# A change to a kernel

A Trainium2 kernel in raw Bass. Each change is traced through the code before it is run; then its result is given, and at the end why.

## The inputs

From the reference program:

~~~python
kernel_name = 'mk_gnn_resnorm_d4_gnn_r16_723f54'
~~~

The reference program's inputs, by name, type and shape:

~~~text
x: float32 [6250, 128]
src: int32 [100000]
dst: int32 [100000]
edge_attr_4: float32 [100000, 4]
edge_attr_8: float32 [100000, 8]
edge_weight: float32 [100000]
L0_gnn_l1_Wl: float32 [128, 128]
L0_gnn_l1_bl: float32 [128]
L0_gnn_l1_Wr: float32 [128, 128]
L0_gnn_l1_br: float32 [128]
L0_gnn_l1_att: float32 [128]
L0_gnn_l1_Wres: float32 [128, 128]
L0_gnn_l1_bias: float32 [128]
L0_gnn_l2_Wl: float32 [128, 128]
L0_gnn_l2_bl: float32 [128]
L0_gnn_l2_Wr: float32 [128, 128]
L0_gnn_l2_br: float32 [128]
L0_gnn_l2_att: float32 [128]
L0_gnn_l2_Wres: float32 [128, 128]
L0_gnn_l2_bias: float32 [128]
L1_gnn_W1: float32 [257, 128]
L1_gnn_b1: float32 [128]
L1_gnn_W2: float32 [128, 128]
L1_gnn_b2: float32 [128]
L1_gnn_U1: float32 [256, 128]
L1_gnn_c1: float32 [128]
L1_gnn_U2: float32 [128, 128]
L1_gnn_c2: float32 [128]
L2_gnn_W1_s: float32 [32, 32]
L2_gnn_W1_v: float32 [32, 32]
L2_gnn_mW0: float32 [8, 64]
L2_gnn_mb0: float32 [64]
L2_gnn_mW1: float32 [64, 64]
L2_gnn_mb1: float32 [64]
L2_gnn_mW2: float32 [64, 128]
L2_gnn_mb2: float32 [128]
L2_gnn_W2_s: float32 [64, 64]
L2_gnn_W2_v: float32 [64, 32]
L2_gnn_Ws_s: float32 [32, 32]
L2_gnn_Ws_v: float32 [32, 32]
L3_gnn_W1_w: float32 [128, 128]
L3_gnn_W1_b: float32 [128]
~~~

## The kernel

This version passes the check below. Parts that the changes do not touch are left out, as marked.

~~~python
from contextlib import ExitStack
import concourse.bass as bass
from concourse import mybir
P = 128
NODES = 6250
EDGES = 100000
D = 128
WINDOWS = -(-NODES // P)
NPAD = WINDOWS * P
GROUP = 4
UNROLL = 8
STEP = GROUP * UNROLL
BLOCKS = 7
TABLE = BLOCKS * P
TILES_B = -(-(EDGES // P + WINDOWS + 1) // STEP) * STEP
TILES_A = -(-(EDGES // P + 2 * WINDOWS + 1) // STEP) * STEP
# ... lines 17 to 28 left out
AX = mybir.AxisListType
assert TILES_A <= TABLE and NBATCH * BATCH == WINDOWS and COUNT_P * 800 == EDGES
def wait(eng, sem, value):
    if isinstance(value, int) and value <= 0:
        return
    eng.wait_ge(sem, value)
def uses(q, r, ring):
    return r * (UNROLL // ring) + q // ring
def run_groups(eng, groups, stages):
    last = max(lag for lag, _ in stages)
    def peeled(g):
        for lag, f in stages:
            if 0 <= g - lag < groups:
                f(g - lag, (g - lag) % UNROLL, (g - lag) // UNROLL)
    head = 2 * UNROLL
    for g in range(head):
        peeled(g)
    with eng.Fori(head // UNROLL, groups // UNROLL) as r:
        for q in range(UNROLL):
            for lag, f in stages:
                back = (lag - q + UNROLL - 1) // UNROLL if lag > q else 0
                f(r * UNROLL + (q - lag), (q - lag) % UNROLL, r - back)
    for g in range(groups, groups + last):
        peeled(g)
# ... lines 53 to 65 left out
def allocate(nc, ctx, t):
    def sb(name, shape, dt=F32):
        return ctx.enter_context(nc.sbuf_tensor(name, shape, dt))
    def dram(name, shape, dt=F32):
        return nc.dram_tensor(name, shape, dt, kind="Internal").ap()
# ... lines 71 to 76 left out
    t.offsets = {n: sb(f"offsets_{n}", [P, BLOCKS], I32) for n in ("A", "B", "Bprev", "ew", "ea4", "ea8")}
# ... lines 78 to 80 left out
    t.same = {x: sb(f"same_{x}", [P, TABLE]) for x in "AB"}
# ... lines 82 to 114 left out
def prepare_schedule(nc, t, x, src, dst, edge_weight, edge_attr_4, edge_attr_8):
    with nc.cleanup_on_exit(), ExitStack() as ctx:
        def sem(name):
            return nc.alloc_semaphore("ps" + "_" + name)
        def sb(name, shape, dt=F32):
            return ctx.enter_context(nc.sbuf_tensor("ps_" + name, shape, dt))
# ... lines 121 to 157 left out
        with nc.Block() as block:
# ... lines 159 to 203 left out
            def _(dve):
# ... lines 205 to 210 left out
                step(dve.tensor_scalar(t.ident[:, :], t.iota_f[:, :], t.iota_p[:, :], None, ALU.is_equal))
# ... lines 212 to 227 left out
                step(dve.memset(tile0["B"][:, 0:1], 0.0))
                step(dve.tensor_tensor_scan(tile0["B"][:, 1:], t.ones[:, 0:WINDOWS], tiles[:, :], 0.0, ALU.mult, ALU.add))
                step(dve.tensor_tensor(tile0["A"][:, :], tile0["B"][:, :], t.iota_f[:, 0:WINDOWS + 1], ALU.add))
                step(dve.scalar_tensor_tensor(out=shift["B"][:, :], in0=tiles[:, :], scalar=-float(P), in1=count[:, :],
                                              op0=ALU.mult, op1=ALU.add))
                step(dve.tensor_scalar(shift["A"][:, :], shift["B"][:, :], -float(P), None, ALU.add))
                step(dve.tensor_scalar(shift["A"][:, WINDOWS - 1:], shift["A"][:, WINDOWS - 1:], float(P), None, ALU.add))
                for k in "AB":
                    step(dve.tensor_scalar(last_f[k][:, :], tile0[k][:, 1:], -1.0, 0.0, ALU.add, ALU.max))
                    step(dve.tensor_copy(t.last_tile[k][:, :], last_f[k][:, :]))
                    for b in range(BLOCKS):
# ... lines 239 to 243 left out
                        if k == "A":
                            step(dve.tensor_scalar(junk[:, 0:WINDOWS], tile0["A"][:, 0:WINDOWS], tile, 0.0, ALU.is_equal, ALU.add,
# ... lines 246 to 249 left out
                    if k == "B":
                        step(dve.tensor_scalar(t.start["B"][:, :], pos[:, :], float(EDGE0), None, ALU.add))
# ... lines 252 to 259 left out
                step(dve.tensor_scalar(edge_f[:, :], t.start["B"][:, :], -1.0, None, ALU.add))
                step(dve.tensor_copy(t.offsets["Bprev"][:, :], edge_f[:, :]))
                for name, k in (("ew", 1), ("ea4", 4), ("ea8", 8)):
                    step(dve.tensor_scalar(edge_f[:, :], t.start["B"][:, :], -float(EDGE0), float(k), ALU.add, ALU.mult))
                    step(dve.tensor_copy(t.offsets[name][:, :], edge_f[:, :]))
def prepare_tables(nc, t):
    with nc.cleanup_on_exit(), ExitStack() as ctx:
        def sem(name):
            return nc.alloc_semaphore("pt" + "_" + name)
        def sb(name, shape, dt=F32):
            return ctx.enter_context(nc.sbuf_tensor("pt_" + name, shape, dt))
        src_i = {k: sb(f"src_i_{k}", [P, BLOCKS, P], I32) for k in "AB"}
        src_f = {k: sb(f"src_f_{k}", [P, BLOCKS, P]) for k in "AB"}
        width = {"A": P, "B": P + 2}
# ... lines 274 to 306 left out
        def gather(pool, out, source, name, b):
            return pool.indirect_dma_start(
                out=out, out_offset=None, in_=source.rearrange("(n o) -> n o", o=1),
                in_offset=bass.IndirectOffsetOnAxis(ap=t.offsets[name][:, b:b + 1], axis=0))
        with nc.Block() as block:
# ... lines 312 to 336 left out
            def _(dve):
# ... lines 338 to 346 left out
                f = dst_f["B"]
                step(dve.tensor_tensor(seg[:, :, :], f[:, :, 1:P + 1], f[:, :, 0:P], ALU.not_equal))
                step(dve.tensor_scalar(seg[:, :, :], seg[:, :, :], -BIG, None, ALU.mult))
                step(dve.tensor_tensor(last[:, :, :], f[:, :, 1:P + 1], f[:, :, 2:P + 2], ALU.is_equal))
                step(dve.scalar_tensor_tensor(out=last[:, :, :].rearrange("p b e -> p (b e)"), in0=last[:, :, :].rearrange("p b e -> p (b e)"),
                                              scalar=float(FAR), in1=rel["B"][:, :, :].rearrange("p b e -> p (b e)"), op0=ALU.mult, op1=ALU.add))
                dve.engine_nop().then_inc(s_ready, 1)
                dve.wait_ge(s_wrow, 64)
                for k in "AB":
                    step(dve.memset(t.same[k][:, 0:1], 0.0))
                    step(dve.tensor_tensor(t.same[k][:, 1:], wrow[k][:, 1:], wrow[k][:, 0:TABLE - 1], ALU.is_equal))
                step(dve.tensor_scalar(t.newwin[:, :], t.same["A"][:, :], -1.0, BIG, ALU.add, ALU.mult))
# ... lines 359 to 370 left out
def gather_rows(pool, t, sched, groups, table, width, slots, rows, s_rows_used, used_per_group, s_index, s_gathered, s_tick):
    def stage(g, q, r):
        wait(pool, s_gathered[q], 16 * GROUP * r)
        wait(pool, s_rows_used, (g - UNROLL + 1) * used_per_group)
        pool.sem_inc(s_tick, 1)
        pool.tensor_copy(slots[:, q, :], t.src[sched][:, bass.ds(g * GROUP, GROUP)]).then_inc(s_index, 1)
        wait(pool, s_index, g + 1)
        pool.sem_inc(s_tick, 1)
        for j in range(GROUP):
            pool.indirect_dma_start(out=rows[:, q, j, 0:width], out_offset=None, in_=table,
                                    in_offset=bass.IndirectOffsetOnAxis(ap=slots[:, q, j:j + 1], axis=0)).then_inc(s_gathered[q], 16)
    run_groups(pool, groups, [(0, stage)])
def load_windows(nc, sp, t, sched, g, table, out, sem):
    _, windows = nc.values_load_multi_w_load_instructions(
        t.window_row[sched][0:1, bass.ds(g * GROUP, GROUP)], engines=[mybir.EngineType.SP], min_val=0, max_val=WINDOWS - 1)
    for j in range(GROUP):
        sp.dma_start(out[:, j, :], table.rearrange("(w p) d -> w p d", p=P)[bass.ds(windows[j], 1)]
# ... lines 388 to 390 left out
def load_last(nc, sp, t, sched, b, slab, out, sem):
# ... lines 392 to 394 left out
    for w in range(BATCH):
        sp.dma_start(out[:, w, :], slab[bass.ds(tiles[w], 1)].rearrange("w p d -> p (w d)")).then_inc(sem, 16)
# ... lines 397 to 402 left out
        def sb(name, shape, dt=F32):
            return ctx.enter_context(nc.sbuf_tensor(f"an{layer}_" + name, shape, dt))
# ... lines 405 to 409 left out
        acc = sb("acc", [P, 2, BATCH, D + 1])
# ... lines 411 to 498 left out
                last.then_inc(s_wturn, 1)
                pe.wait_ge(s_wt, 1)
                for b in range(NBATCH):
                    p = b % 2
                    if layer == 0:
                        pe.wait_ge(s_in[p], 16 * (b // 2 + 1))
                    else:
                        pe.wait_ge(s_h, b + 1)
                    wait(pe, s_ht, b)
                    for w in range(BATCH):
                        last = pe.transpose(turned[:, w // 4, (w % 4) * P:(w % 4 + 1) * P], H[:, p, w, :], t.ident[:, :])
                    last.then_inc(s_turn, 1)
                    pe.wait_ge(s_ht, b + 1)
                    for w in range(BATCH):
                        n = b * BATCH + w
                        wait(pe, s_o, n - 3)
                        pe.matmul(prod[:, n % 4, 0:3 * P], HT[:, w, :], WT[:, :, :].rearrange("k m n -> k (m n)"),
                                  start=True, stop=True).then_inc(s_prod, 1)
def attention_sweep(nc, t, layer, att):
    groups = TILES_A // GROUP
    C = D + 1
    with nc.cleanup_on_exit(), ExitStack() as ctx:
        def sem(name):
            return nc.alloc_semaphore(f"as{layer}" + "_" + name)
        def sb(name, shape, dt=F32):
            return ctx.enter_context(nc.sbuf_tensor(f"as{layer}_" + name, shape, dt))
        def ps(name, shape):
            return ctx.enter_context(nc.psum_tensor(f"as{layer}_" + name, shape, F32))
        slots = sb("slots", [P, UNROLL, GROUP], I32)
        rows = sb("rows", [P, UNROLL, GROUP, C + 1])
        xr = sb("xr", [P, 4, GROUP, C])
        dst_row = sb("dst_row", [P, 4, GROUP * P])
        hot_t = sb("hot_t", [P, 4, GROUP, P])
        outside = sb("outside", [P, 2, GROUP, P])
        relu = sb("relu", [P, 2, GROUP, P])
        att_row = sb("att_row", [P, P])
        part = sb("part", [P, 2, GROUP])
        score = sb("score", [P, 4, GROUP])
# ... lines 537 to 543 stand in the diff
        score_row = ps("score_row", [P, GROUP, P])
        edge_max = ps("edge_max", [P, 512])
        total = ps("total", [P, 2, 512])
        s_att = sem("s_att")
        s_init = sem("s_init")
        s_tick = sem("s_tick")
        s_index = sem("s_index")
        s_pace = sem("s_pace")
        s_gathered = [sem(f"s_gathered{q}") for q in range(UNROLL)]
        s_window = [sem(f"s_window{q}") for q in range(4)]
        s_hot = sem("s_hot")
        s_z = sem("s_z")
        s_relu = sem("s_relu")
        s_outside = sem("s_outside")
        s_part = sem("s_part")
        s_score = sem("s_score")
        s_row = sem("s_row")
        s_tmax = sem("s_tmax")
        s_max = sem("s_max")
        s_emax = sem("s_emax")
        s_sub = sem("s_sub")
        s_args = sem("s_args")
        s_exps = sem("s_exps")
        s_weight = sem("s_weight")
        s_total = sem("s_total")
        s_acc = sem("s_acc")
        s_stored = [sem(f"s_stored{q}") for q in range(4)]
        def pair(ap, h):
            return ap[:, h, 0:2 * C]
        with nc.Block() as block:
            @block.gpsimd
            def _(pool):
                gather_rows(pool, t, "A", groups, t.xl[layer], C, slots, rows, s_total, 1, s_index, s_gathered, s_tick)
            @block.sync
            def _(sp):
                sp.dma_start(att_row[:, :], row(att)).then_inc(s_att, 16)
                def stage(g, q, r):
                    wait(sp, s_z, g - 3)
                    wait(sp, s_hot, g - 3)
                    load_windows(nc, sp, t, "A", g, t.xr[layer], xr[:, q % 4], s_window[q % 4])
                    sp.dma_start(dst_row[:, q % 4, :], t.dst_rows["A"].rearrange("(g j) e -> g (j e)", j=GROUP)[bass.ds(g, 1)]
                                 .to_broadcast([P, GROUP * P])).then_inc(s_window[q % 4], 16)
                run_groups(sp, groups, [(0, stage)])
                for q in range(4):
                    sp.wait_ge(s_stored[q], 16 * groups // 4)
            @block.scalar
            def _(act):
                def store(g, q, r):
                    wait(act, s_acc, GROUP * (g + 1))
                    act.dma_start(t.slab_att[layer][bass.ds(g * GROUP, GROUP)].rearrange("j p c -> p j c"), acc[:, q % 4]).then_inc(s_stored[q % 4], 16)
                def relu_z(g, q, r):
                    wait(act, s_z, g + 1)
                    wait(act, s_score, g - 1)
                    act.activation(relu[:, q % 2].rearrange("p (h j) d -> p h j d", h=2),
                                   z[:, q % 2, :, 0:2 * C].rearrange("p h (j c) -> p h j c", c=C)[:, :, :, 1:], ACT.Relu).then_inc(s_relu, 1)
                def outside_t(g, q, r):
                    wait(act, s_hot, g + 1)
                    wait(act, s_max, g - 1)
# ... lines 602 to 616 stand in the diff
                                         start=True, stop=True)
                    last.then_inc(s_emax, 1)
                def z_g(g, q, r):
                    wait(pe, s_gathered[q], 16 * GROUP * (r + 1))
                    wait(pe, s_window[q % 4], 16 * (GROUP + 1) * (uses(q, r, 4) + 1))
                    wait(pe, s_hot, g + 1)
                    wait(pe, s_relu, g - 1)
                    wait(pe, s_score, g - 1)
                    for h in range(2):
                        pe.matmul(pair(z[:, q % 2], h), t.ident[:, :], rows[:, q, 2 * h:2 * h + 2, 0:C], start=True, stop=False,
                                  skip_group_check=True)
                        for j in (2 * h, 2 * h + 1):
                            c = (j % 2) * C
                            last = pe.matmul(z[:, q % 2, h, c:c + C], hot_t[:, q % 4, j, :], xr[:, q % 4, j, :], start=False, stop=True,
                                             skip_group_check=True)
                    last.then_inc(s_z, 1)
                def total_g(g, q, r):
                    wait(pe, s_weight, g + 1)
                    wait(pe, s_acc, GROUP * g)
                    for j in range(GROUP):
                        last = pe.matmul(total[:, j // 2, (j % 2) * C:(j % 2 + 1) * C], weight[:, q % 2, j, :], rows[:, q, j, 1:C + 1],
                                         start=True, stop=True)
                    last.then_inc(s_total, 1)
                def score_row_g(g, q, r):
                    wait(pe, s_score, g + 1)
                    wait(pe, s_max, g)
                    for j in range(GROUP):
# ... lines 644 to 650 stand in the diff
                dve.memset(run_max[:, 0:1], -BIG)
                dve.memset(acc[:, 3, GROUP - 1, :], 0.0).then_inc(s_init, 1)
                dve.wait_ge(s_init, 1)
                dve.wait_ge(s_att, 16)
                dve.tensor_scalar(att_row[:, :], att_row[:, :], 0.8, None, ALU.mult).then_inc(s_init, 1)
                dve.wait_ge(s_init, 2)
                def max_g(g, q, r):
                    wait(dve, s_row, g + 1)
                    wait(dve, s_outside, g + 1)
                    dve.sem_inc(s_pace, 1)
                    for j in range(GROUP):
                        last = dve.tensor_tensor_reduce(outside[:, q % 2, j, :], score_row[:, j, :], outside[:, q % 2, j, :], 1.0, -BIG,
                                                        ALU.add, ALU.max, tile_max[:, q % 2, j:j + 1])
                    last.then_inc(s_tmax, 1)
                    wait(dve, s_tmax, g + 1)
                    dve.tensor_tensor_scan(run_max[:, bass.ds(g * GROUP + 1, GROUP)], t.newwin[:, bass.ds(g * GROUP, GROUP)],
                                           tile_max[:, q % 2, :], run_max[:, bass.ds(g * GROUP, 1)], ALU.add, ALU.max).then_inc(s_max, 1)
                def hot_g(g, q, r):
                    wait(dve, s_window[q % 4], 16 * (GROUP + 1) * (uses(q, r, 4) + 1))
                    wait(dve, s_emax, g - 3)
                    dve.tensor_scalar(hot_t[:, q % 4].rearrange("p j e -> p (j e)"), dst_row[:, q % 4, :], t.iota_p[:, :], None,
                                      ALU.is_equal).then_inc(s_hot, 1)
                def weight_g(g, q, r):
                    wait(dve, s_exps, g + 1)
# ... lines 675 to 681 stand in the diff
                    for j in range(GROUP):
                        last = dve.tensor_tensor_reduce(relu[:, q % 2, j, :], relu[:, q % 2, j, :], att_row[:, :], 1.0, 0.0,
                                                        ALU.mult, ALU.add, part[:, q % 2, j:j + 1])
                    last.then_inc(s_part, 1)
                    wait(dve, s_part, g + 1)
                    wait(dve, s_row, g - 3)
                    dve.tensor_tensor(score[:, q % 4, :].rearrange("p (h j) -> p h j", h=2), part[:, q % 2, :].rearrange("p (h j) -> p h j", h=2),
                                      z[:, q % 2, :, 0:2 * C].rearrange("p h (j c) -> p h j c", c=C)[:, :, :, 0],
                                      ALU.add).then_inc(s_score, 1)
                def args_g(g, q, r):
                    wait(dve, s_exps, g - 1)
                    wait(dve, s_max, g + 1)
                    dve.tensor_tensor(args[:, q % 2, GROUP:], run_max[:, bass.ds(g * GROUP, GROUP)], t.newwin[:, bass.ds(g * GROUP, GROUP)],
                                      ALU.add)
                    wait(dve, s_emax, g + 1)
                    dve.tensor_tensor(args[:, q % 2, 0:GROUP], score[:, q % 4, :], edge_max[:, (q % 2) * GROUP:(q % 2 + 1) * GROUP],
                                      ALU.subtract).then_inc(s_sub, 1)
                    wait(dve, s_sub, g + 1)
                    dve.tensor_scalar(args[:, q % 2, 0:GROUP], args[:, q % 2, 0:GROUP], 0.0, None, ALU.min)
                    dve.tensor_tensor(args[:, q % 2, GROUP:], args[:, q % 2, GROUP:], run_max[:, bass.ds(g * GROUP + 1, GROUP)],
                                      ALU.subtract).then_inc(s_args, 1)
                def acc_g(g, q, r):
                    wait(dve, s_total, g + 1)
                    wait(dve, s_stored[q % 4], 16 * uses(q, r, 4))
# ... lines 706 to 714 stand in the diff
    step(dve.tensor_scalar(mean, mean, 1.0 / D, None, ALU.mult))
    step(dve.tensor_tensor(y, y, bcast_last(mean, D), ALU.subtract))
    step(dve.tensor_tensor(square, y, y, ALU.mult))
    step(dve.tensor_reduce(var, square, AX.X, ALU.add))
    dve.tensor_scalar(var, var, 1.0 / D, EPS, ALU.mult, ALU.add).then_inc(s_var, 1)
    dve.wait_ge(s_sd, n)
    inverse_root(dve, step, var, dev, inv, tmp)
    step(dve.tensor_tensor(y, y, bcast_last(inv, D), ALU.mult))
def inverse_root(dve, step, value, root, inv, tmp):
    step(dve.reciprocal(inv, root))
    step(dve.tensor_tensor(tmp, inv, inv, ALU.mult))
    step(dve.tensor_tensor(tmp, tmp, value, ALU.mult))
    step(dve.tensor_scalar(tmp, tmp, -0.5, 1.5, ALU.mult, ALU.add))
    step(dve.tensor_tensor(inv, inv, tmp, ALU.mult))
def turn_batch(pe, t, bank, source):
    for w in range(BATCH):
        last = pe.transpose(bank[:, w // 4, (w % 4) * P:(w % 4 + 1) * P], source[:, w, :], t.ident[:, :])
    return last
def copy_batch(act, out, bank):
    act.activation(out[:, 0:4, :], bank[:, 0, :].rearrange("p (w n) -> p w n", w=4), ACT.Copy)
    return act.activation(out[:, 4:7, :], bank[:, 1, 0:3 * P].rearrange("p (w n) -> p w n", w=3), ACT.Copy)
def max_nodes(nc, t, W1, b1):
    with nc.cleanup_on_exit(), ExitStack() as ctx:
        def sem(name):
            return nc.alloc_semaphore("mn_" + name)
        def sb(name, shape, dt=F32):
            return ctx.enter_context(nc.sbuf_tensor("mn_" + name, shape, dt))
        W = sb("W", [P, 2, P])
        bias = sb("bias", [P, P])
        acc = sb("acc", [P, 2, BATCH, D + 1])
        res = sb("res", [P, 2, BATCH, D])
        x = sb("x", [P, 2, BATCH, D])
        y = sb("y", [P, 2, BATCH, D])
        square = sb("square", [P, BATCH, D])
        rec = sb("rec", [P, BATCH])
        stats = sb("stats", [P, 5, BATCH])
        yT = sb("yT", [P, BATCH, P])
# ... lines 752 to 818 left out
                    act.activation(stats[:, 2, :], stats[:, 1, :], ACT.Sqrt).then_inc(s_sd, 1)
                    act.wait_ge(s_turn, b + 1)
                    wait(act, s_prod, b * BATCH)
                    copy_batch(act, yT, turned).then_inc(s_yt, 1)
            @block.tensor
            def _(pe):
                pe.wait_ge(s_w, 32)
                for b in range(NBATCH):
                    pe.wait_ge(s_y, b + 1)
                    wait(pe, s_yt, b)
                    turn_batch(pe, t, turned, y[:, b % 2]).then_inc(s_turn, 1)
                    pe.wait_ge(s_yt, b + 1)
                    for w in range(BATCH):
                        n = b * BATCH + w
                        wait(pe, s_o, n - 3)
                        pe.matmul(prod[:, n % 4, 0:2 * D], yT[:, w, :], W[:, :, :].rearrange("p k n -> p (k n)"),
                                  start=True, stop=True).then_inc(s_prod, 1)
def max_sweep(nc, t, W1, W2):
    groups = TILES_B // GROUP
    E = GROUP * P
    with nc.cleanup_on_exit(), ExitStack() as ctx:
        def sem(name):
            return nc.alloc_semaphore("ms_" + name)
        def sb(name, shape, dt=F32):
            return ctx.enter_context(nc.sbuf_tensor("ms_" + name, shape, dt))
        def ps(name, shape):
            return ctx.enter_context(nc.psum_tensor("ms_" + name, shape, F32))
        slots = sb("slots", [P, UNROLL, GROUP], I32)
        rows = sb("rows", [P, UNROLL, GROUP, D])
        hb = sb("hb", [P, 4, GROUP, D])
        dst_row = sb("dst_row", [P, 4, E])
        seg_row = sb("seg_row", [P, 4, E])
        ew_row = sb("ew_row", [1, 4, E])
        W1c = sb("W1c", [1, D])
        W2_sb = sb("W2", [P, D])
        hot_t = sb("hot_t", [P, 2, GROUP, P])
        hidden_sb = sb("hidden", [P, 2, E])
# ... lines 856 to 862 stand in the diff
        turned = ps("turned", [P, 2, E])
        total = ps("total", [P, 2, GROUP, P])
        s_w = sem("s_w")
        s_init = sem("s_init")
        s_tick = sem("s_tick")
        s_index = sem("s_index")
        s_gathered = [sem(f"s_gathered{q}") for q in range(UNROLL)]
        s_window = [sem(f"s_window{q}") for q in range(4)]
        s_hot = sem("s_hot")
        s_degree = sem("s_degree")
        s_hidden = sem("s_hidden")
        s_relu = sem("s_relu")
        s_message = sem("s_message")
        s_running = sem("s_running")
        s_turned = sem("s_turned")
        s_edge = sem("s_edge")
        s_pick = sem("s_pick")
        s_total = sem("s_total")
        s_acc = sem("s_acc")
        s_summed = sem("s_summed")
        s_stored = [sem(f"s_stored{q}") for q in range(4)]
        LOADS = GROUP + 3
        with nc.Block() as block:
            @block.gpsimd
            def _(pool):
                gather_rows(pool, t, "B", groups, t.ha, D, slots, rows, s_hidden, 1, s_index, s_gathered, s_tick)
            @block.sync
            def _(sp):
                sp.dma_start(W1c[:, :], W1[2 * D:2 * D + 1, :]).then_inc(s_w, 16)
                sp.dma_start(W2_sb[:, :], W2).then_inc(s_w, 16)
                def stage(g, q, r):
                    k = q % 4
                    wait(sp, s_hidden, g - 3)
                    wait(sp, s_hot, g - 3)
                    wait(sp, s_running, g - 3)
                    load_windows(nc, sp, t, "B", g, t.hb, hb[:, k], s_window[k])
                    for out, table in ((dst_row, t.dst_rows["B"]), (seg_row, t.seg_rows)):
                        sp.dma_start(out[:, k, :], table.rearrange("(g j) e -> g (j e)", j=GROUP)[bass.ds(g, 1)]
                                     .to_broadcast([P, E])).then_inc(s_window[k], 16)
                    sp.dma_start(ew_row[:, k, :], t.ew_rows.rearrange("(g j) e -> g (j e)", j=GROUP)[bass.ds(g, 1)]).then_inc(s_window[k], 16)
                run_groups(sp, groups, [(0, stage)])
                for q in range(4):
                    sp.wait_ge(s_stored[q], 16 * groups // 4)
            @block.scalar
            def _(act):
                def store(g, q, r):
                    wait(act, s_acc, GROUP * (g + 1))
                    wait(act, s_summed, g + 1)
                    act.dma_start(t.slab_max[bass.ds(g * GROUP, GROUP)].rearrange("j p c -> p j c"), acc[:, q % 4]).then_inc(s_stored[q % 4], 16)
                def relu_g(g, q, r):
                    wait(act, s_hidden, g + 1)
                    wait(act, s_message, g - 1)
                    act.activation(hidden_sb[:, q % 2, :], hidden[:, q % 2, :], ACT.Relu).then_inc(s_relu, 1)
                def edge_g(g, q, r):
# ... lines 917 to 923 stand in the diff
                def message_g(g, q, r):
                    wait(pe, s_relu, g + 1)
                    wait(pe, s_running, g - 1)
                    pe.matmul(message[:, q % 2, :], W2_sb[:, :], hidden_sb[:, q % 2, :], start=True, stop=True).then_inc(s_message, 1)
                def hidden_g(g, q, r):
                    wait(pe, s_gathered[q], 16 * GROUP * (r + 1))
                    wait(pe, s_window[q % 4], 16 * LOADS * (uses(q, r, 4) + 1))
                    wait(pe, s_hot, g + 1)
                    wait(pe, s_relu, g - 1)
                    pe.matmul(hidden[:, q % 2, :], W1c[:, :], ew_row[:, q % 4, :], start=True, stop=False, skip_group_check=True)
                    for j in range(GROUP):
                        out = hidden[:, q % 2, j * P:(j + 1) * P]
                        pe.matmul(out, rows[:, q, j, :], t.ident[:, :], start=False, stop=False, skip_group_check=True)
                        last = pe.matmul(out, hb[:, q % 4, j, :], hot_t[:, q % 2, j, :], start=False, stop=True, skip_group_check=True)
                    last.then_inc(s_hidden, 1)
                def turn_g(g, q, r):
                    wait(pe, s_running, g + 1)
                    wait(pe, s_edge, g - 1)
                    for j in range(GROUP):
                        last = pe.transpose(turned[:, q % 2, j * P:(j + 1) * P], running[:, q % 2, j * P:(j + 1) * P], t.ident[:, :])
                    last.then_inc(s_turned, 1)
                def total_g(g, q, r):
                    wait(pe, s_pick, g + 1)
                    wait(pe, s_edge, g + 1)
                    wait(pe, s_acc, GROUP * (g - 1))
# ... lines 949 to 955 stand in the diff
                dve.memset(acc[:, 3, GROUP - 1, :], 0.0).then_inc(s_init, 1)
                dve.wait_ge(s_init, 1)
                def hot_g(g, q, r):
                    wait(dve, s_window[q % 4], 16 * LOADS * (uses(q, r, 4) + 1))
                    wait(dve, s_hidden, g - 1)
# ... lines 961 to 967 stand in the diff
                    wait(dve, s_running, g)
                    dve.tensor_tensor_scan(running[:, q % 2, :], seg_row[:, q % 4, :], message[:, q % 2, :],
                                           running[:, (q - 1) % 2, E - 1:E], ALU.add, ALU.max).then_inc(s_running, 1)
                def pick_g(g, q, r):
                    wait(dve, s_total, g - 1)
                    for j in range(GROUP):
                        last = dve.tensor_scalar(pick[:, q % 2, j, :], t.iota_f[:, :], t.lastrel[:, bass.ds(g * GROUP + j, 1)],
                                                 None, ALU.is_equal)
                    last.then_inc(s_pick, 1)
                def degree_g(g, q, r):
# ... lines 978 to 984 stand in the diff
                    wait(dve, s_stored[q % 4], 16 * uses(q, r, 4))
                    for j in range(GROUP):
                        before = acc[:, q % 4, j - 1, 0:D] if j else acc[:, (q - 1) % 4, GROUP - 1, 0:D]
# ... lines 988 to 994 stand in the diff
        def sem(name):
            return nc.alloc_semaphore("un_" + name)
        def sb(name, shape, dt=F32):
            return ctx.enter_context(nc.sbuf_tensor("un_" + name, shape, dt))
        U1_sb = sb("U1", [P, 2, D])
        U2_sb = sb("U2", [P, D])
        c1_col = sb("c1_col", [P, 1])
        c2_row = sb("c2_row", [P, D])
        b2_row = sb("b2_row", [P, D])
        WP = sb("WP", [P, 2, D])
        acc = sb("acc", [P, 2, BATCH, D + 1])
        x1 = sb("x1", [P, 2, BATCH, D])
        agg = sb("agg", [P, BATCH, D])
        deg = sb("deg", [P, 4, BATCH])
        has = sb("has", [P, BATCH])
        inT = sb("inT", [P, 2, BATCH, P])
        hidT = sb("hidT", [P, BATCH, P])
        y = sb("y", [P, 2, BATCH, D])
        square = sb("square", [P, BATCH, D])
        stats = sb("stats", [P, 5, BATCH])
        yT = sb("yT", [P, BATCH, P])
        O = sb("O", [P, 2, BATCH, 2 * D])
        left = ctx.enter_context(nc.psum_tensor("un_left", [P, 4, 512], F32))
        right = ctx.enter_context(nc.psum_tensor("un_right", [P, 4, 512], F32))
        s_zero = sem("s_zero")
        s_w = sem("s_w")
        s_scaled = sem("s_scaled")
        s_in = [sem(f"s_in{p}") for p in range(2)]
        s_dve = sem("s_dve")
        s_deg = sem("s_deg")
        s_root = sem("s_root")
        s_agg = sem("s_agg")
        s_turn = sem("s_turn")
        s_int = sem("s_int")
        s_hid = sem("s_hid")
        s_hidt = sem("s_hidt")
        s_upd = sem("s_upd")
# ... lines 1032 to 1042 left out
        with nc.Block() as block:
# ... lines 1044 to 1047 left out
            def _(sp):
# ... lines 1049 to 1059 left out
                def load(b):
                    p = b % 2
                    wait(sp, s_used, b - 1)
                    load_last(nc, sp, t, "B", b, t.slab_max, acc[:, p], s_in[p])
# ... lines 1064 to 1155 left out
def equi_sweep(nc, t, mW0, mb0, mW1, mb1, mW2, mb2):
    groups = TILES_B // GROUP
# ... lines 1158 to 1161 left out
    with nc.cleanup_on_exit(), ExitStack() as ctx:
        def sem(name):
            return nc.alloc_semaphore("es_" + name)
        def sb(name, shape, dt=F32):
            return ctx.enter_context(nc.sbuf_tensor("es_" + name, shape, dt))
        def ps(name, shape):
            return ctx.enter_context(nc.psum_tensor("es_" + name, shape, F32))
        slots = sb("slots", [P, UNROLL, GROUP], I32)
        rows = sb("rows", [P, UNROLL, GROUP, D])
# ... lines 1171 to 1185 left out
        acc = sb("acc", [P, 4, GROUP, M])
# ... lines 1187 to 1197 left out
        s_gathered = [sem(f"s_gathered{q}") for q in range(UNROLL)]
# ... lines 1199 to 1213 left out
        s_acc = sem("s_acc")
        s_stored = [sem(f"s_stored{q}") for q in range(4)]
        with nc.Block() as block:
            @block.gpsimd
            def _(pool):
                pool.memset(W0[:, :, :], 0.0).then_inc(s_zero, 1)
                gather_rows(pool, t, "B", groups, t.sv, D, slots, rows, s_msg, 1, s_index, s_gathered, s_tick)
            @block.sync
            def _(sp):
# ... lines 1223 to 1230 left out
                def store(g, q, r):
                    wait(sp, s_acc, GROUP * (g + 1))
                    sp.dma_start(t.slab_equi[bass.ds(g * GROUP, GROUP)].rearrange("j p c -> p j c"), acc[:, q % 4]).then_inc(s_stored[q % 4], 16)
                run_groups(sp, groups, [(0, store)])
                for q in range(4):
                    sp.wait_ge(s_stored[q], 16 * groups // 4)
            @block.scalar
            def _(act):
                act.wait_ge(s_w, 16 * 9)
                act.wait_ge(s_init, 1)
                def radial_g(g, q, r):
                    wait(act, s_turned, g - 1)
                    act.activation(radial[:, q % 2], t.ea8[:, bass.ds(g * GROUP, GROUP), :], ACT.Copy).then_inc(s_radial, 1)
# ... lines 1244 to 1255 left out
                def scaled_g(g, q, r):
                    wait(act, s_gathered[q], 16 * GROUP * (r + 1))
                    wait(act, s_msg, g - 1)
                    for j in range(GROUP):
                        last = act.activation(scaled[:, q % 2, j, :], rows[:, q, j, :], ACT.Copy,
                                              scale=t.ea4[:, bass.ds(g * GROUP + j, 1), 0])
                    last.then_inc(s_scaled, 1)
                run_groups(act, groups, [(3, hid1_g), (0, radial_g), (1, radial_t_g), (2, hid0_g), (3, scaled_g)])
            @block.tensor
            def _(pe):
                pe.wait_ge(s_w, 16 * 9)
                pe.wait_ge(s_init, 1)
                def turn_g(g, q, r):
# ... lines 1269 to 1289 left out
                def total_g(g, q, r):
                    wait(pe, s_pick, g + 1)
                    wait(pe, s_msg, g + 1)
                    wait(pe, s_acc, GROUP * g)
# ... lines 1294 to 1296 left out
                run_groups(pe, groups, [(0, turn_g), (1, h0_g), (2, h1_g), (3, weights_g), (4, total_g)])
            @block.vector
            def _(dve):
# ... lines 1300 to 1302 left out
                def pick_g(g, q, r):
                    wait(dve, s_total, g - 1)
                    for j in range(GROUP):
                        last = dve.tensor_scalar(pick[:, q % 2, j, :], t.iota_f[:, :], t.dstrel["B"][:, bass.ds(g * GROUP + j, 1)],
                                                 None, ALU.is_equal)
# ... lines 1308 to 1310 left out
                def msg_g(g, q, r):
                    k = q % 2
                    sh = t.ea4[:, bass.ds(g * GROUP, GROUP), 1:4].unsqueeze(3).to_broadcast([P, GROUP, 3, U])
# ... lines 1314 to 1334 left out
                def acc_g(g, q, r):
                    wait(dve, s_total, g + 1)
                    wait(dve, s_stored[q % 4], 16 * uses(q, r, 4))
                    for j in range(GROUP):
                        before = acc[:, q % 4, j - 1, :] if j else acc[:, (q - 1) % 4, GROUP - 1, :]
                        wait(dve, s_acc, g * GROUP + j)
                        dve.scalar_tensor_tensor(out=acc[:, q % 4, j, :], in0=before, scalar=t.same["B"][:, bass.ds(g * GROUP + j, 1)],
                                                 in1=total[:, j, :], op0=ALU.mult, op1=ALU.add).then_inc(s_acc, 1)
                run_groups(dve, groups, [(3, pick_g), (3, msg_g), (4, acc_g)])
def equi_nodes(nc, t, W2_s, W2_v):
# ... lines 1345 to 1347 left out
    with nc.cleanup_on_exit(), ExitStack() as ctx:
        def sem(name):
            return nc.alloc_semaphore("en_" + name)
        def sb(name, shape, dt=F32):
            return ctx.enter_context(nc.sbuf_tensor("en_" + name, shape, dt))
        WB = sb("WB", [P, 2, 5 * U])
        acc = sb("acc", [P, 2, BATCH, 2 * D])
# ... lines 1355 to 1383 left out
        with nc.Block() as block:
# ... lines 1385 to 1388 left out
            def _(sp):
# ... lines 1390 to 1394 left out
                def load(b):
# ... lines 1396 to 1398 left out
                    load_last(nc, sp, t, "B", b, t.slab_equi, acc[:, p], s_in[p])
# ... lines 1400 to 1473 left out
def norm_sweep(nc, t):
    groups = TILES_B // GROUP
    C = D + 1
    with nc.cleanup_on_exit(), ExitStack() as ctx:
        def sem(name):
            return nc.alloc_semaphore("ns_" + name)
        def sb(name, shape, dt=F32):
            return ctx.enter_context(nc.sbuf_tensor("ns_" + name, shape, dt))
        slots = sb("slots", [P, UNROLL, GROUP], I32)
        rows = sb("rows", [P, UNROLL, GROUP, C])
        pick = sb("pick", [P, 2, GROUP, P])
        acc = sb("acc", [P, 4, GROUP, C])
# ... lines 1486 to 1489 left out
        s_gathered = [sem(f"s_gathered{q}") for q in range(UNROLL)]
        s_pick = sem("s_pick")
        s_total = sem("s_total")
        s_acc = sem("s_acc")
        s_stored = [sem(f"s_stored{q}") for q in range(4)]
        with nc.Block() as block:
            @block.gpsimd
            def _(pool):
                gather_rows(pool, t, "B", groups, t.xd, C, slots, rows, s_total, 1, s_index, s_gathered, s_tick)
            @block.sync
            def _(sp):
                def store(g, q, r):
                    wait(sp, s_acc, GROUP * (g + 1))
                    sp.dma_start(t.slab_norm[bass.ds(g * GROUP, GROUP)].rearrange("j p c -> p j c"), acc[:, q % 4]).then_inc(s_stored[q % 4], 16)
                run_groups(sp, groups, [(0, store)])
                for q in range(4):
                    sp.wait_ge(s_stored[q], 16 * groups // 4)
            @block.tensor
            def _(pe):
                def total_g(g, q, r):
                    wait(pe, s_gathered[q], 16 * GROUP * (r + 1))
                    wait(pe, s_pick, g + 1)
                    wait(pe, s_acc, GROUP * (g - 1))
# ... lines 1513 to 1516 left out
                run_groups(pe, groups, [(0, total_g)])
            @block.vector
            def _(dve):
                dve.memset(acc[:, 3, GROUP - 1, :], 0.0).then_inc(s_init, 1)
                dve.wait_ge(s_init, 1)
                def pick_g(g, q, r):
                    wait(dve, s_total, g - 1)
                    for j in range(GROUP):
                        last = dve.tensor_scalar(pick[:, q % 2, j, :], t.iota_f[:, :], t.dstrel["B"][:, bass.ds(g * GROUP + j, 1)],
                                                 None, ALU.is_equal)
                    last.then_inc(s_pick, 1)
                def acc_g(g, q, r):
                    wait(dve, s_total, g + 1)
                    wait(dve, s_stored[q % 4], 16 * uses(q, r, 4))
                    for j in range(GROUP):
                        before = acc[:, q % 4, j - 1, :] if j else acc[:, (q - 1) % 4, GROUP - 1, :]
                        wait(dve, s_acc, g * GROUP + j)
                        dve.scalar_tensor_tensor(out=acc[:, q % 4, j, :], in0=before, scalar=t.same["B"][:, bass.ds(g * GROUP + j, 1)],
                                                 in1=total[:, q % 2, j // 2, (j % 2) * C:(j % 2 + 1) * C], op0=ALU.mult,
                                                 op1=ALU.add).then_inc(s_acc, 1)
                run_groups(dve, groups, [(0, pick_g), (1, acc_g)])
def norm_nodes(nc, t, W1_w, W1_b, out):
    C = D + 1
    with nc.cleanup_on_exit(), ExitStack() as ctx:
        def sem(name):
            return nc.alloc_semaphore("nn_" + name)
        def sb(name, shape, dt=F32):
            return ctx.enter_context(nc.sbuf_tensor("nn_" + name, shape, dt))
# ... lines 1545 to 1547 left out
        acc = sb("acc", [P, 2, BATCH, C])
# ... lines 1549 to 1572 left out
        with nc.Block() as block:
            @block.sync
            def _(sp):
                sp.dma_start(W[:, :], W1_w).then_inc(s_w, 16)
                sp.dma_start(bias[:, :], row(W1_b)).then_inc(s_w, 16)
                def load(b):
                    p = b % 2
                    wait(sp, s_used, b - 1)
                    load_last(nc, sp, t, "B", b, t.slab_norm, acc[:, p], s_in[p])
# ... lines 1582 to 1669 left out
def kernel(**inputs):
# ... lines 1671 to 1675 left out
    arrays, args = {}, {}
    for name in _INS:
        a = _np.ascontiguousarray(inputs[name])
        arrays[f"in_{name}_dram"] = a
        args[name] = nc.dram_tensor(f"in_{name}_dram", a.shape, _mybir.dt.from_np(a.dtype), kind="ExternalInput").ap()
# ... lines 1681 to 1684 left out
    graph_layers(nc, args, *outs)
# ... lines 1686 to 1688 left out
~~~

## The check

Each version is built for the chip and then run in the instruction-level simulator with its race detector on. The run must end, and the outputs must be finite and agree with the reference within bounds. A version can fail by a data race, a semaphore race, a deadlock, NaN or inf, wrong values, a read of memory that it has not written, or a refusal by the build. The simulator fills memory that was never written with NaN and refuses most reads of bytes that still belong to an earlier tile.

## Change 1, to the kernel above

~~~diff
--- before.py
+++ after.py
@@ -537,7 +537,7 @@
         tile_max = sb("tile_max", [P, 2, GROUP])
         run_max = sb("run_max", [P, TILES_A + 1])
         args = sb("args", [P, 2, 2 * GROUP])
-        exps = sb("exps", [P, 2, 2 * GROUP])
+        exps = sb("exps", [P, 4, 2 * GROUP])
         weight = sb("weight", [P, 2, GROUP, P])
         acc = sb("acc", [P, 4, GROUP, C])
         z = ps("z", [P, 2, 2, 512])
@@ -602,15 +602,15 @@
                     act.activation(outside[:, q % 2], hot_t[:, q % 4], ACT.Copy, scale=BIG, bias=-BIG).then_inc(s_outside, 1)
                 def exps_g(g, q, r):
                     wait(act, s_args, g + 1)
-                    wait(act, s_acc, GROUP * (g - 1))
-                    act.activation(exps[:, q % 2, :], args[:, q % 2, :], ACT.Exp).then_inc(s_exps, 1)
-                run_groups(act, groups, [(4, store), (0, relu_z), (0, outside_t), (2, exps_g)])
+                    wait(act, s_acc, GROUP * (g - 3))
+                    act.activation(exps[:, q % 4, :], args[:, q % 2, :], ACT.Exp).then_inc(s_exps, 1)
+                run_groups(act, groups, [(7, store), (1, relu_z), (2, outside_t), (4, exps_g)])
             @block.tensor
             def _(pe):
                 pe.wait_ge(s_init, 1)
                 def edge_max_g(g, q, r):
                     wait(pe, s_max, g + 1)
-                    wait(pe, s_sub, g - 1)
+                    wait(pe, s_sub, g)
                     for j in range(GROUP):
                         o = (q % 2) * GROUP + j
                         last = pe.matmul(edge_max[:, o:o + 1], hot_t[:, q % 4, j, :], run_max[:, bass.ds(g * GROUP + (j + 1), 1)],
@@ -644,7 +644,7 @@
                         last = pe.matmul(score_row[:, j, :], score[:, q % 4, j:j + 1].to_broadcast([P, P]), t.ident[:, :],
                                          start=True, stop=True)
                     last.then_inc(s_row, 1)
-                run_groups(pe, groups, [(2, edge_max_g), (0, z_g), (3, total_g), (1, score_row_g)])
+                run_groups(pe, groups, [(1, z_g), (2, score_row_g), (3, edge_max_g), (5, total_g)])
             @block.vector
             def _(dve):
                 dve.memset(rows[:, :, :, C:C + 1], 1.0)
@@ -675,7 +675,7 @@
                     wait(dve, s_total, g - 1)
                     for j in range(GROUP):
                         last = dve.tensor_scalar(weight[:, q % 2, j, :], t.iota_f[:, :], t.dstrel["A"][:, bass.ds(g * GROUP + j, 1)],
-                                                 exps[:, q % 2, j:j + 1], ALU.is_equal, ALU.mult)
+                                                 exps[:, q % 4, j:j + 1], ALU.is_equal, ALU.mult)
                     last.then_inc(s_weight, 1)
                 def score_g(g, q, r):
                     wait(dve, s_relu, g + 1)
@@ -706,9 +706,9 @@
                     for j in range(GROUP):
                         before = acc[:, q % 4, j - 1, :] if j else acc[:, (q - 1) % 4, GROUP - 1, :]
                         wait(dve, s_acc, g * GROUP + j)
-                        dve.scalar_tensor_tensor(out=acc[:, q % 4, j, :], in0=before, scalar=exps[:, q % 2, GROUP + j:GROUP + j + 1],
+                        dve.scalar_tensor_tensor(out=acc[:, q % 4, j, :], in0=before, scalar=exps[:, q % 4, GROUP + j:GROUP + j + 1],
                                                  in1=total[:, j // 2, (j % 2) * C:(j % 2 + 1) * C], op0=ALU.mult, op1=ALU.add).then_inc(s_acc, 1)
-                run_groups(dve, groups, [(2, max_g), (0, hot_g), (3, weight_g), (1, score_g), (2, args_g), (3, acc_g)])
+                run_groups(dve, groups, [(3, max_g), (4, args_g), (5, weight_g), (0, hot_g), (6, acc_g), (1, score_g)])
 def normalise(dve, step, y, stats, square, s_var, s_sd, n):
     mean, var, dev, inv, tmp = (stats[:, i, :] for i in range(5))
     step(dve.tensor_reduce(mean, y, AX.X, ALU.add))
@@ -856,7 +856,7 @@
         running = sb("running", [P, 2, E])
         edge_major = sb("edge_major", [P, 2, GROUP, P])
         pick = sb("pick", [P, 2, GROUP, P])
-        degree = sb("degree", [P, 2, GROUP])
+        degree = sb("degree", [P, UNROLL, GROUP])
         acc = sb("acc", [P, 4, GROUP, D + 1])
         hidden = ps("hidden_ps", [P, 2, E])
         message = ps("message", [P, 2, E])
@@ -917,7 +917,7 @@
                     wait(act, s_turned, g + 1)
                     wait(act, s_total, g - 1)
                     act.activation(edge_major[:, q % 2].rearrange("p j e -> p (j e)"), turned[:, q % 2, :], ACT.Copy).then_inc(s_edge, 1)
-                run_groups(act, groups, [(4, store), (0, relu_g), (2, edge_g)])
+                run_groups(act, groups, [(6, store), (1, relu_g), (4, edge_g)])
             @block.tensor
             def _(pe):
                 pe.wait_ge(s_w, 32)
@@ -949,7 +949,7 @@
                     for j in range(GROUP):
                         last = pe.matmul(total[:, q % 2, j, :], pick[:, q % 2, j, :], edge_major[:, q % 2, j, :], start=True, stop=True)
                     last.then_inc(s_total, 1)
-                run_groups(pe, groups, [(1, message_g), (0, hidden_g), (2, turn_g), (3, total_g)])
+                run_groups(pe, groups, [(1, hidden_g), (2, message_g), (4, turn_g), (5, total_g)])
             @block.vector
             def _(dve):
                 dve.memset(running[:, 1, E - 1:E], 0.0)
@@ -961,7 +961,8 @@
                     dve.tensor_scalar(hot_t[:, q % 2].rearrange("p j e -> p (j e)"), dst_row[:, q % 4, :], t.iota_p[:, :], None,
                                       ALU.is_equal).then_inc(s_hot, 1)
                     wait(dve, s_hot, g + 1)
-                    dve.tensor_reduce(degree[:, q % 2, :], hot_t[:, q % 2], AX.X, ALU.add).then_inc(s_degree, 1)
+                    wait(dve, s_summed, g - 7)
+                    dve.tensor_reduce(degree[:, q, :], hot_t[:, q % 2], AX.X, ALU.add).then_inc(s_degree, 1)
                 def running_g(g, q, r):
                     wait(dve, s_message, g + 1)
                     wait(dve, s_turned, g - 1)
@@ -978,7 +979,7 @@
                     wait(dve, s_stored[q % 4], 16 * uses(q, r, 4))
                     wait(dve, s_degree, g + 1)
                     wait(dve, s_summed, g)
-                    dve.tensor_tensor_scan(acc[:, q % 4, :, D], t.same["B"][:, bass.ds(g * GROUP, GROUP)], degree[:, q % 2, :],
+                    dve.tensor_tensor_scan(acc[:, q % 4, :, D], t.same["B"][:, bass.ds(g * GROUP, GROUP)], degree[:, q, :],
                                            acc[:, (q - 1) % 4, GROUP - 1, D:], ALU.mult, ALU.add).then_inc(s_summed, 1)
                 def acc_g(g, q, r):
                     wait(dve, s_total, g + 1)
@@ -988,7 +989,7 @@
                         wait(dve, s_acc, g * GROUP + j)
                         dve.scalar_tensor_tensor(out=acc[:, q % 4, j, 0:D], in0=before, scalar=t.same["B"][:, bass.ds(g * GROUP + j, 1)],
                                                  in1=total[:, q % 2, j, :], op0=ALU.mult, op1=ALU.add).then_inc(s_acc, 1)
-                run_groups(dve, groups, [(0, hot_g), (1, running_g), (1, degree_g), (2, pick_g), (3, acc_g)])
+                run_groups(dve, groups, [(3, running_g), (0, hot_g), (6, degree_g), (4, pick_g), (6, acc_g)])
 def update_nodes(nc, t, b2, U1, c1, U2, c2, W1_s, W1_v, Ws_s, Ws_v):
     inv = 1.0 / 32 ** 0.5
     with nc.cleanup_on_exit(), ExitStack() as ctx:
~~~

### Trace

1. Hunks in diff order.
   - `exps` goes from 2 to 4 slots.
   - `exps_g` writes slot `q % 4` and waits `GROUP * (g - 3)`. ACT lags become store 7, relu_z 1, outside_t 2, exps_g 4.
   - `edge_max_g` waits `s_sub, g` instead of `g - 1`.
   - PE lags become z 1, score_row 2, edge_max 3, total 5.
   - `weight_g` and attention `acc_g` read `exps[:, q % 4]`.
   - DVE order becomes max 3, args 4, weight 5, hot 0, acc 6, score 1.
   - max_sweep: `degree` goes from 2 to 8 slots. ACT lags are store 6, relu 1, edge 4; PE lags are hidden 1, message 2, turn 4, total 5.
   - `hot_g` gains `wait(dve, s_summed, g - 7)` and writes `degree[:, q, :]`; `degree_g` reads the same index.
   - max_sweep DVE order becomes running 3, hot 0, degree 6, pick 4, acc 6.

2. Loop arithmetic. TILES_A: 781 + 98 + 1 = 880, rounded to 896, so 224 groups. TILES_B: 781 + 49 + 1 = 831, rounded to 832, so 208 groups. Both divide by 8. The peeled head has 16 trips, more than the largest lag, 7. In the loop at r = 2, q = 0, lag 7: `back` = (7 + 7) // 8 = 1, giving g = 9, slot 1, r = 1, and 8·1 + 1 = 9. The tail runs `last` further trips per engine, so ACT handles store(223) at trip 230. Every wait value is positive in the loop; the smallest is `g - 7` = 9 for hot(16).

3. Can the attention engines lock? At trip i, DVE starts with max(i-3), which needs score_row(i-3) and outside(i-3), both from trip i-1. args(i-4) needs edge_max(i-4), PE trip i-1, and exps(i-6). weight(i-5) needs exps(i-5), ACT trip i-1. hot(i) needs `s_emax` i-3, hence edge_max(i-4), PE trip i-1. acc(i-6) needs total(i-6), PE trip i-1, and store(i-10). score(i-1) needs relu(i-1), ACT trip i, which needs z(i-1), PE trip i.
   z(i-1) needs hot(i-1), from DVE trip i-1. ACT's leading store(i-7) needs acc(i-7), also DVE trip i-1. score therefore has no path back to itself.

4. Rest of PE trip i: score_row(i-2) needs score(i-2), trip i-1, and max(i-3), first on DVE in trip i. edge_max(i-3) needs max(i-3) and args(i-4), which needs edge_max(i-4), trip i-1. total(i-5) needs weight(i-5), and acc(i-6) in DVE trip i. Those need no PE work of trip i. ACT's exps(i-4) needs args(i-4) of the same DVE trip and acc(i-8). SP(i) needs z(i-4) and hot(i-4); Pool(i) needs total(i-8), PE trip i-3. No cycle; the shorter first and last trips only drop nodes.

5. Is the new `exps` ring guarded? exps(8) writes slot 0, last filled by exps(4). Its wait is 4·5 = 20, reached when acc(4)'s fourth increment lands (16 + 4). weight(4), the other reader, precedes acc(4): acc waits `s_total`, whose total(4) waited `s_weight`. Both readers index `q % 4`. The early waits of 0 or less belong to unused slots.

6. Is the `edge_max` bank safe? PE writes `edge_max[:, o:o + 1]` while DVE subtracts from the same 2 KiB bank; both halves of the `q % 2` split lie in it. The Trainium skill's PSUM page says two engines on one bank and quadrant collide even at disjoint columns.
   Now max(g) is issued before args(g-1), so `s_max` g+1 alone would let edge_max(g) run beside the subtract of g-1. For g = 5, `s_sub` must be 5, reached when args(4)'s subtract completes. args(5) then waits `s_emax` 6. The hunk's stronger wait closes this collision.

7. Other attention rings, with the longer distances.
   - `score`, 4 slots: score(g) at DVE trip g+1 overwrites g-4. args(g-4) ran at trip g and waited `s_sub` g-3 after its read; score_row(g-4) is covered by `s_row` g-3.
   - `hot_t`, 4 slots: edge_max(g-4) is covered by `s_emax` g-3, with z(g-4) before it on PE; outside(g-4) is covered by max(g-4)'s `s_outside` wait at DVE trip g-1.
   - `z`: `s_relu` and `s_score` at g-1 release both readers of g-2. `relu` and `outside` are held by `s_score` and `s_max` at g-1.
   - `args`: `s_exps` g-1 covers exps(g-2). `weight`: `s_total` g-1 covers total(g-2).
   - `score_row`: `s_max` g covers its one slot. `total`: `s_acc` 4g covers both banks.
   - `run_max`: max(g+1) may be in flight while args(g) reads. It writes columns 4g+5 to 4g+8; args reads 4g to 4g+4. Disjoint.
   - `rows`: gather(g) waits total(g-8), and z(g-8) ran earlier on PE.
   - `acc`: acc(g) waits store(g-4), which is ACT trip g+3 against DVE trip g+6.

8. Can max_sweep lock? DVE trip i: running(i-3) needs message(i-3) and turn(i-5), both PE trip i-1. hot(i) needs hidden(i-2), PE trip i-1, and scan(i-8), DVE trip i-2. degree(i-6) needs store(i-10). pick(i-4) and acc(i-6) need total(i-6), PE trip i-1.
   PE trip i: hidden(i-1) needs hot(i-1); message(i-2) needs relu(i-2) and running(i-4); turn(i-4) needs running(i-4) and edge(i-6); total(i-5) needs pick(i-5), edge(i-5), acc(i-7). All are from trip i-1 or earlier.
   ACT trip i: store(i-6) needs DVE trip i; relu(i-1) needs hidden(i-1) and edge(i-4) needs turn(i-4), both PE trip i. DVE and PE trip i need nothing from ACT trip i. SP(i) needs running(i-4), DVE trip i-1, ahead of hot(i). Acyclic.

9. `degree` ring: the reduce for g = 8 writes slot 0, read by scan 0. Its wait is `s_summed` 1, reached exactly when scan 0 finishes at DVE trip 6. The scan of g reads `degree[:, q, :]` after `s_degree` g+1. Both stages get q = g mod 8, so indices agree; index 7 is inside UNROLL = 8.

10. The `s_degree` wait now comes six trips late. Could hot(g) overwrite `hot_t[:, q % 2]` while the reduce of g-2 still reads it? hot(g-1), issued after that reduce on DVE, is followed by `wait(dve, s_hot, g + 1)` with its own g. The Trainium skill's PSUM page calls the VectorE queue strict FIFO, and the DRAIN section of its VectorE page has the next operation held until the pipe empties. hot(g-1)'s completion therefore follows the reduce of g-2. For g = 2 the wait is `s_hot` 2, already in the peeled head. PE's reader hidden(g-2) is released by `s_hidden` g-1. Closed.

11. Remaining max_sweep storage. `seg_row`, 4 slots: running(g) reads it three trips after hot, and SP reloads only after `s_running` shows running(g-4). `running`, `message`, `turned`, `edge_major`, `pick` and `total` keep two slots, with waits naming the consumer of g-2; `total` waits 4(g-1), the end of acc(g-2). Each 512-column fp32 PSUM slot is one bank, so adjacent groups use different banks. `acc` is stored only after both `s_acc` and `s_summed`, and overwritten only after store(g-4).

12. Legality and space: `exps[:, q % 4, j:j + 1]` remains a [P, 1] fp32 SBUF scalar, and the reduce output keeps its shape. Growth is 64 bytes in one sweep and 96 in the other per partition. No engine changes for any operand.

13. Weighing: no fault was found. The riskiest new access is PE's `edge_max` write beside DVE's subtract from the same bank, closed by `wait(pe, s_sub, g)`. Next is reuse of `hot_t` after its reduce, closed by the intervening `s_hot` wait. The forecast is that the deeper pipeline will pass.

Verdict before the run: it passes the check (chance of passing: 93 in 100).

### Result

The version passed the check.

## Why change 1 passed

A near version deadlocked:

~~~text
DeadlockException: Deadlock detected!
simulate(): machine quiescent with 5 timeline(s) still parked — deadlock:
  Core 0: DVE waits for ACT, ACT waits for DVE.
  The program has branches, so an instruction said to be still to come may never run.
  Core 0: DVE is stuck at I-17022 (EventSemaphore, just before kernel.py:981): ms_s_stored0 (Sem128) is 0 and must be >= 16. ACT I-15919 (DMACopy, kernel.py:911) would add 16, but comes 1 instruction after I-15918, where ACT is stuck; 5 more instructions would add to it.
[cut]
~~~

From that version to this one:

~~~diff
--- before.py
+++ after.py
@@ -857,5 +857,5 @@
         edge_major = sb("edge_major", [P, 2, GROUP, P])
         pick = sb("pick", [P, 2, GROUP, P])
-        degree = sb("degree", [P, 2, GROUP])
+        degree = sb("degree", [P, UNROLL, GROUP])
         acc = sb("acc", [P, 4, GROUP, D + 1])
         hidden = ps("hidden_ps", [P, 2, E])
@@ -962,5 +962,6 @@
                                       ALU.is_equal).then_inc(s_hot, 1)
                     wait(dve, s_hot, g + 1)
-                    dve.tensor_reduce(degree[:, q % 2, :], hot_t[:, q % 2], AX.X, ALU.add).then_inc(s_degree, 1)
+                    wait(dve, s_summed, g - 7)
+                    dve.tensor_reduce(degree[:, q, :], hot_t[:, q % 2], AX.X, ALU.add).then_inc(s_degree, 1)
                 def running_g(g, q, r):
                     wait(dve, s_message, g + 1)
@@ -979,5 +980,5 @@
                     wait(dve, s_degree, g + 1)
                     wait(dve, s_summed, g)
-                    dve.tensor_tensor_scan(acc[:, q % 4, :, D], t.same["B"][:, bass.ds(g * GROUP, GROUP)], degree[:, q % 2, :],
+                    dve.tensor_tensor_scan(acc[:, q % 4, :, D], t.same["B"][:, bass.ds(g * GROUP, GROUP)], degree[:, q, :],
                                            acc[:, (q - 1) % 4, GROUP - 1, D:], ALU.mult, ALU.add).then_inc(s_summed, 1)
                 def acc_g(g, q, r):
@@ -989,5 +990,5 @@
                         dve.scalar_tensor_tensor(out=acc[:, q % 4, j, 0:D], in0=before, scalar=t.same["B"][:, bass.ds(g * GROUP + j, 1)],
                                                  in1=total[:, q % 2, j, :], op0=ALU.mult, op1=ALU.add).then_inc(s_acc, 1)
-                run_groups(dve, groups, [(3, running_g), (0, hot_g), (1, degree_g), (4, pick_g), (6, acc_g)])
+                run_groups(dve, groups, [(3, running_g), (0, hot_g), (6, degree_g), (4, pick_g), (6, acc_g)])
 def update_nodes(nc, t, b2, U1, c1, U2, c2, W1_s, W1_v, Ws_s, Ws_v):
     inv = 1.0 / 32 ** 0.5
~~~

The easiest break was max_sweep's `degree_g`, which waits for slot storage before its scan. In the near version it ran at lag 1, with `acc_g` at 6 and the ACT store at 6. At DVE trip 5, degree(4) waits `s_stored[0]` for 16·uses = 16. Only store(0) supplies that, and it waits `s_acc` 4 from acc(0), which DVE issues at trip 6, behind the blocked wait. The message matches: `ms_s_stored0` is 0, must be 16, and ACT is parked one instruction before its DMACopy. That the parked wait is `s_acc` is likely, since scan 0 had already met `s_summed` 1.

`(6, degree_g)` moves degree(4) to trip 10, after acc(0) at trip 6 and store(0). The original kernel kept lag 1 safely because its acc lag was 3: acc(0) came at trip 3.

The later scan keeps seven degree groups alive, since hot(g+6) precedes scan g. Hence `UNROLL` = 8 slots, matching `q` indices and `wait(dve, s_summed, g - 7)`: hot(8) needs scan 0, already issued at trip 6. Lag 6 with two slots was not run. The rule, from the code and the message: an in-order engine must not wait on something that depends on its own later instruction.

The trace in hindsight. The forecast was right. Step 8 decided it: degree(i-6) needs store(i-10), whose acc ran four DVE trips earlier; step 9 closed the eight-slot ring. Step 13 ranked the `edge_max` bank as riskiest and did not name this storage cycle, though step 8 had closed it.

Step 10 is false in "has the next operation held until the pipe empties": the same section of the Trainium skill adds that a next op that is not held starts earlier. Its argument for reduce(g-2) before hot(g) therefore rests on less than it claims. The pass settles that doubt for the checker only; an overlap on the chip was not run.

The recounted group totals, semaphore values, trips, columns and the 64 and 96 byte growths hold.

To carry over. When stages of a software pipeline are given new lags, check every stage that waits for slot storage, not only the last writer: its lag must leave the store's own producer earlier on the same in-order engine. Then recount the ring for values kept alive by the later reader.
